# A change to a kernel

A Trainium2 kernel in raw Bass. Each change is traced through the code before it is run; then its result is given, and at the end why.

## The inputs

From the reference program:

~~~python
kernel_name = 'mk_gps_d1_gnn_r8_09e7db'
~~~

The reference program's inputs, by name, type and shape:

~~~text
x: float32 [6250, 512]
src: int32 [100000]
dst: int32 [100000]
L0_gnn_W_src: float32 [512, 512]
L0_gnn_b_src: float32 [512]
L0_gnn_W_dst: float32 [512, 512]
L0_gnn_b_dst: float32 [512]
L0_gnn_W_val: float32 [512, 512]
L0_gnn_b_val: float32 [512]
L0_gnn_attn_l: float32 [8, 64]
L0_gnn_attn_r: float32 [8, 64]
L0_mix_Wq: float32 [512, 512]
L0_mix_Wk: float32 [512, 512]
L0_mix_Wv: float32 [512, 512]
L0_mix_Wo: float32 [512, 512]
L0_mix_omega_q: float32 [64, 64]
L0_mix_omega_k: float32 [64, 64]
L0_ffn_gate_w: float32 [1, 512, 8]
L0_ffn_experts: float32 [8, 512, 512]
~~~

## The kernel

This version passes the check below. Parts that the changes do not touch are left out, as marked.

~~~python
import concourse.bass as bass
from concourse import mybir
from contextlib import ExitStack
FP32 = mybir.dt.float32
INT32 = mybir.dt.int32
BF16 = mybir.dt.bfloat16
ALU = mybir.AluOpType
ACT = mybir.ActivationFunctionType
AX = mybir.AxisListType
N, D = 6250, 512
E = 100000
H, F = 8, 64
P = 125
T = N // P
ET = E // P
KC = D // 128
GT = 2 * P
G = N // GT
C = H // 2
NCH = 16
CL = E // NCH
CT = CL // P
X = 8
CAP = N // X
SLOT = 112
XT = 7
XR = SLOT * XT
# ... lines 28 to 34 stand in the diff
FAR = -1.0e30
BITS = 30
SINK = 8
SCALE = F ** -0.5
class Steps:
    def __init__(self, eng, sem, passed=None):
        self.passed = passed
        self.eng, self.sem, self.base, self.n, self.i, self.per = eng, sem, 0, 0, 0, 0
    def loop(self, i, per):
        if self.per == 0:
            self.base += self.n
        self.n, self.i, self.per = 0, i, per
    def end(self, trips):
        assert self.n == self.per, (self.n, self.per)
        self.base, self.n, self.i, self.per = self.base + trips * self.per, 0, 0, 0
    def done(self, ins, apart=False):
        self.n += 1
        ins.then_inc(self.sem, 1)
        self.eng.wait_ge(self.sem, self.i * self.per + self.base + self.n)
        if apart:
            self.eng.sem_inc(self.passed, 1)
def trips(eng, n, trip):
    trip(0)
    with eng.Fori(1, n) as i:
        trip(i)
def staggered(eng, step, steps=None):
# ... lines 61 to 72 left out
def gps_layer(nc, x, srcT, dstT, dst, W_src, b_src, W_dst, b_dst, W_val, b_val, attn_l, attn_r,
              Wq, Wk, Wv, Wo, omega_q, omega_k, gate_w, experts, out):
    ctx = ExitStack()
    with ctx:
        def sb(name, shape, dt=FP32):
            return ctx.enter_context(nc.sbuf_tensor(name, shape, dt))
        def sem(name):
            return ctx.enter_context(nc.semaphore(name))
        def dram(name, shape):
            return nc.dram_tensor(name, shape, FP32, kind="Internal").ap()
        el_tab = dram("el_tab", (N, H))
        er_tab = dram("er_tab", (N, H))
# ... lines 85 to 90 stand in the diff
        R1 = sb("R1", [128, 26024])
        R2 = sb("R2", [128, 16384])
        xnT_all = R1[:, 0:KC * N].rearrange("p (k n) -> p k n", k=KC)
        scan_d = R1[:, 0:CL]
        scan_e = R1[:, CL:2 * CL]
        scan_m = R1[:, 2 * CL:3 * CL]
        scan_p = R1[:, 3 * CL:4 * CL + 1]
        acc = R1[0:P, 0:T * D].rearrange("p (t n) -> p t n", t=T)
        accd = R1[0:P, T * D:T * D + T * H].rearrange("p (t h) -> p t h", t=T)
        EW = R2[0:P, 0:ET * H].rearrange("p (t h) -> p t h", h=H)
        WS = [R2[:, 6400 + 2048 * i:8448 + 2048 * i].rearrange("p (k n) -> p k n", k=KC) for i in range(4)]
# ... lines 102 to 108 stand in the diff
        s_prod = R1[:, 4096:6144].rearrange("p (k n) -> p k n", k=KC)
        s_al = R1[:, 6144:6656]
        s_ar = R1[:, 6656:7168]
        s_bs = R1[:, 7168:7680]
        s_bd = R1[:, 7680:8192]
# ... lines 114 to 120 stand in the diff
        halves = sb("halves", [128, 128])
        before = sb("before", [128, 128])
        omk = sb("omk", [128, 128])
        omq = sb("omq", [128, 128])
        half2 = sb("half2", [128, 2])
# ... lines 126 to 128 left out
        gw = sb("gw", [128, KC, X])
        eps = sb("eps", [128, 1])
        kvb = R1[:, 25000:25512].rearrange("p (c n) -> p c n", c=C)
        kob = R1[:, 25512:26024].rearrange("p (c n) -> p c n", c=C)
# ... lines 133 to 139 stand in the diff
        xn = [wk(2048 + 1024 * b, 1024).rearrange("p (j n) -> p j n", j=2) for b in range(2)]
        elr_sb = wk(4096, 32).rearrange("p (j n) -> p j n", j=2)
        st6 = wk(4128, 12).rearrange("p (j n) -> p j n", j=2)
# ... lines 143 to 160 left out
        cand = wk(0, 64).rearrange("p (k c) -> p k c", k=NCH)
        candv = wk(64, 32)
        ends = wk(96, 4)
        cfl = wk(100, 2)
# ... lines 165 to 179 left out
        slot_s = sb("slot_s", [P, T], INT32)
        slot_g = sb("slot_g", [P, T], INT32)
        rcnt = sb("rcnt", [P, T])
        noff = sb("noff", [P, T])
        tb = [sb(f"tb{i}", [P, T]) for i in range(3)]
        sm = sb("sm", [P, 8, X])
        smi = sb("smi", [P, 4, X], INT32)
# ... lines 187 to 190 left out
        xf = [R1[0:P, 3072 + D * (NF + s):3584 + D * (NF + s)] for s in range(NF)]
        ps = ctx.enter_context(nc.psum_tensor("ps", [128, 8, 512], FP32))
        def two(b, rows=128):
# ... lines 194 to 210 stand in the diff
        xT_loaded = [sem(f"xT_loaded{b}") for b in range(2)]
        val_written = [sem(f"val_written{j}") for j in range(2)]
        xm_in = [sem(f"xm_in{j}") for j in range(2)]
        xm_out = [sem(f"xm_out{j}") for j in range(2)]
        logits_in = [sem(f"logits_in{h_}") for h_ in range(2)]
# ... lines 216 to 221 left out
        def rows(tab, t):
            return tab[bass.ds(t * P, P), :]
        block = ctx.enter_context(nc.Block())
        @block.sync
        def _(sp_):
# ... lines 227 to 233 left out
            with nc.allow_non_contiguous_dma(reason="small"):
                eng.dma_start(gw[:, :, :], gate_w.rearrange("o (k p) e -> p (o k) e", p=128)).then_inc(S["omega_params"], 16)
            def load_x(g, b, used):
                if used is not None:
                    eng.wait_ge(S["xn_ready"], used)
                for j in range(2):
                    eng.dma_start(x_in[b][0:P, j, :], rows(x, 2 * g + j)).then_inc(x_loaded[b], 16)
# ... lines 241 to 254 stand in the diff
            eng.dma_start(w_vg, W_val.rearrange(wv4, p=128)).then_inc(S["val_params"], 16)
            for w_, m_ in ((w_k, Wk), (w_v, Wv), (w_q, Wq)):
                eng.dma_start(w_, m_.rearrange(wv4, p=128)).then_inc(S["proj_params"], 16)
            eng.wait_ge(S["consts_ready"], 1)
# ... lines 259 to 264 stand in the diff
            eng.wait_ge(S["elr_written"], 32 * G)
            def load_xT(g, b, used):
                if used is not None:
                    eng.wait_ge(S["v_psum"], used)
                eng.dma_start(xT[b], xnT_all[:, :, bass.ds(g * GT, GT)]).then_inc(xT_loaded[b], 16)
# ... lines 270 to 274 left out
            def trip(i):
                load_xT(2 * i + 1, 1, 4 * i)
                store_val(2 * i, 0)
                load_xT(2 * i + 2, 0, 4 * i + 2)
                store_val(2 * i + 1, 1)
            trips(eng, G // 2, trip)
# ... lines 281 to 286 stand in the diff
                    eng.dma_start(xm[0:P, j, :], rows(x, 2 * g + j)).then_inc(xm_in[j], 16)
                for j in range(2):
                    eng.wait_ge(S["xm_ready"], 2 * g + j + 1)
                    eng.dma_start(rows(xm_tab, 2 * g + j), xm[0:P, j, :]).then_inc(xm_out[j], 16)
# ... lines 291 to 306 left out
                eng.sem_inc(S["sp_passed"], 1)
# ... lines 308 to 336 left out
            def trip(i):
                load_xs(2 * i + 1, 1, 2 * i)
                store_y(2 * i, 0)
                load_xs(2 * i + 2, 0, 2 * i + 1)
                store_y(2 * i + 1, 1)
# ... lines 342 to 346 left out
            def trip(i):
                for s in range(NF):
                    eng.wait_ge(out_done[s], 16 * i)
                    eng.dma_start(xf[s], rows(x1_tab, NF * i + s)).then_inc(xf_loaded[s], 16)
                for s in range(NF):
                    eng.wait_ge(S["out_ready"], NF * i + s + 1)
                    eng.dma_start(rows(out, NF * i + s), xf[s]).then_inc(out_done[s], 16)
# ... lines 354 to 357 left out
        def _(eng):
            st = Steps(eng, S["pool_step"], S["pool_passed"])
            for t_ in (omk, omq):
                st.done(eng.memset(t_[:, :], 0.0))
            eng.sem_inc(S["consts_ready"], 1)
# ... lines 363 to 368 left out
            st.done(eng.affine_select(out=ident[:, :], in_=ident[:, :], compare_op=ALU.not_equal, fill=1.0, base=0,
                                      pattern=[[-1, 128]], channel_multiplier=1))
            st.done(eng.affine_select(out=before[:, :], in_=before[:, :], compare_op=ALU.is_ge, fill=1.0, base=0,
                                      pattern=[[-1, 128]], channel_multiplier=1))
            for r in range(2):
# ... lines 374 to 416 stand in the diff
            st.done(eng.memset(one125[:, :], float(P)))
            st.done(eng.memset(zrow[:, :], 0.0))
            st.done(eng.iota(thr[:, :], pattern=[[0, 1]], base=P, channel_multiplier=P, allow_small_or_imprecise_dtypes=True))
            st.done(eng.iota(sm[:, 4, :], pattern=[[XR, X]], base=0, channel_multiplier=0, allow_small_or_imprecise_dtypes=True))
# ... lines 421 to 436 stand in the diff
                for s in range(4 * q, 4 * q + 4):
                    eng.indirect_dma_start(out=ring[:, s, :], out_offset=None, in_=val_tab[:, :],
                                           in_offset=bass.IndirectOffsetOnAxis(ap=vidx[:, s:s + 1], axis=0))\
                        .then_inc(gathered[q], 16)
            def report(q, n):
# ... lines 442 to 447 stand in the diff
                    if q >= 2:
# ... lines 449 to 458 stand in the diff
                eng.indirect_dma_start(out=xs_tab[:, :], out_offset=bass.IndirectOffsetOnAxis(ap=slot_s[:, t:t + 1], axis=0),
                                       in_=acc[:, t, :], in_offset=None,
                                       bounds_check=ROWS - 1, oob_is_err=False).then_inc(S["scattered"], 16)
# ... lines 462 to 464 left out
            for t in range(T):
                if t >= NF:
                    eng.wait_ge(S["out_ready"], t - NF + 1)
                eng.indirect_dma_start(out=yg[t % NF], out_offset=None, in_=y_tab[:, :],
                                       in_offset=bass.IndirectOffsetOnAxis(ap=slot_g[:, t:t + 1], axis=0))\
                    .then_inc(yg_loaded[t % NF], 16)
        @block.tensor
        def _(pe):
            pe.sem_inc(S["tile_free"], RING)
            pe.sem_inc(S["onehot_free"], 2)
            pe.sem_inc(S["acc_free"], 2)
# ... lines 476 to 497 left out
            def trip(i):
                turn(2 * i, 0, 2 * i - 1)
                logits(2 * i - 1, 1)
                turn(2 * i + 1, 1, 2 * i)
                logits(2 * i, 0)
# ... lines 503 to 512 left out
            def group(g, b, u):
# ... lines 514 to 553 left out
                for c in range(C):
                    last = mm(chunk(0, c, 0, GT), omq[:, :], ts3[:, c, :])
                last.then_inc(S["fq_psum"], 1)
                pe.wait_ge(S["vg_read"], 2 * g + 2)
                for c in range(C):
                    last = mm(chunk(2, c, 0, GT), halves[:, :], ts23[:, c, :])
                last.then_inc(S["lq_psum"], 1)
            def trip(i):
                group(2 * i, 0, i)
                group(2 * i + 1, 1, i)
            trips(pe, G // 2, trip)
            group(G - 1, 0, G // 2)
# ... lines 566 to 602 stand in the diff
                hi = pe.value_load(hi_tab[0:1, bass.ds(c + 1, 1)], min_val=0, max_val=ET // 2 - 1)
                a = c % 2
                pe.wait_ge(S["acc_free"], c + 1)
                o512 = ps[0:P, bass.ds(2 * a, 1), :].rearrange("p a n -> p (a n)")
# ... lines 607 to 616 left out
                            m.then_inc(S["tile_free"], 1)
# ... lines 618 to 643 left out
            def trip(i):
                pe.wait_ge(S["col_ready"], i + 1)
                mm(ps[0:P, 0, 0:X], ones[0:P, 0:P], sm[:, 0, :]).then_inc(S["col_psum"], 1)
            trips(pe, SINK, trip)
            def trip(i):
                pe.wait_ge(S["cnt_ready"], i + 1)
                mm(ps[0:P, 1, 0:X], ones[0:P, 0:P], sm[:, 1, :]).then_inc(S["cnt_psum"], 1)
# ... lines 651 to 668 left out
            def trip(i):
                for m in range(2 * XT):
                    routed(i * 2 * XT + m, m % 2, 2 * i + m // XT)
            trips(pe, X // 2, trip)
        @block.scalar
        def _(act):
            st = Steps(act, S["act_step"])
# ... lines 676 to 701 left out
            def group(g):
# ... lines 703 to 718 left out
                fn(ts2, two(0), ACT.Square, scale=SCALE).then_inc(S["qt_copied"], 1)
                v_copy(1)
                act.wait_ge(S["fq_read"], g + 1)
                fn(ts, ts, ACT.Exp).then_inc(S["qexp_done"], 1)
                act.wait_ge(S["lq_read"], g + 1)
                fn(ts2, ts2, ACT.Exp, scale=-0.5).then_inc(S["qexp_done"], 1)
# ... lines 725 to 738 stand in the diff
                    fn(absd[s][0:P, :], iota_f[0:P, :], ACT.Abs, bias=negdst[:, bass.ds(2 * u + s, 1)]).then_inc(S["act_step"], 1)
                    act.wait_ge(S["act_step"], k2 + c + 1)
                    act.wait_ge(S["onehot_free"], k2 + 1)
                    fn(onehot[s][0:P, :], absd[s][0:P, :], ACT.Relu, scale=-1.0, bias=1.0).then_inc(S["onehot_ready"], 1)
# ... lines 743 to 778 left out
            def trip(i):
                for s in range(2):
                    n = 2 * i + s
                    act.wait_ge(S["xs_transposed"], n + 1)
                    act.wait_ge(S["y_psum"], n)
                    fn(xsT[s], ps[:, 4 + s, 0:KC * SLOT], ACT.Copy).then_inc(S["xsT_copied"], 1)
            trips(act, X * XT // 2, trip)
        @block.vector
        def _(v):
            st = Steps(v, S["dve_step"], S["dve_passed"])
# ... lines 789 to 795 left out
            v.sem_inc(S["welr_ready"], 1)
# ... lines 797 to 806 left out
            def add_bias(g):
                v.wait_ge(S["elr_psum"], g + 1)
                v.wait_ge(S["elr_written"], 32 * g)
                v.tensor_tensor(out=elr_sb[0:P, :, :], in0=ps[0:P, 4, 0:32].rearrange("p (j n) -> p j n", j=2),
                                in1=belr[:, :].unsqueeze(1).to_broadcast([P, 2, 2 * H]), op=ALU.add).then_inc(S["elr_ready"], 1)
            def trip(i):
                st.loop(i, 8)
                for b in range(2):
                    v.wait_ge(S["xn_transposed"], 4 * i)
# ... lines 816 to 823 stand in the diff
            add_bias(G - 1)
            v.wait_ge(S["elr_written"], 32 * G)
            v.wait_ge(S["elr_psum"], G)
            for b in range(2):
                v.wait_ge(xT_kept[b], 16 * (G // 2 + 1 - b))
            v.memset(vext[:, :, :, 128:129], 1.0).then_inc(S["v_ones"], 1)
# ... lines 830 to 836 left out
                    v.tensor_tensor(out=vout[:, j, :], in0=ps[0:P, 2, :], in1=bval[:, :], op=ALU.add).then_inc(S["vg_read"], 1)
# ... lines 838 to 841 left out
                    v.tensor_scalar(phi[0:P, j, :], ps[0:P, 4, :], FCLAMP, None, ALU.min).then_inc(S["fk_read"], 1)
                    v.tensor_scalar(nk[0:P, j, :], ps[0:P, 7, 0:H], EPS_PHI * EPS_PHI, None, ALU.max).then_inc(S["fk_read"], 1)
# ... lines 844 to 852 left out
                v.tensor_tensor(out=kvacc[:, :, :], in0=kvacc[:, :, :], in1=ps[:, 5:7, 0:258], op=ALU.add).then_inc(S["kv_added"], 1)
                v.wait_ge(S["fq_psum"], g + 1)
                v.tensor_scalar(ts, two(0), FCLAMP, None, ALU.min).then_inc(S["fq_read"], 1)
                v.wait_ge(S["lq_psum"], g + 1)
                v.tensor_scalar(ts2, two(2), EPS_PHI * EPS_PHI, None, ALU.max).then_inc(S["lq_read"], 1)
                v.wait_ge(S["qexp_done"], 2 * g + 2)
                st.done(v.tensor_scalar(ts2, ts2, EPS_PHI, None, ALU.max))
                v.tensor_tensor(out=xnT_all[:, :, bass.ds(g * GT, GT)], in0=ts3, in1=ts23, op=ALU.mult).then_inc(S["phiq_ready"], 1)
            trips(v, G, trip)
            st.end(G)
            v.wait_ge(S["kv_added"], G)
            kv4 = kvacc[:, :, :].rearrange("p b (q n) -> p (b q) n", n=129)
            for r in range(2):
                h_ = slice(F * r, F * r + F)
                for c in range(C):
# ... lines 868 to 921 stand in the diff
            st.done(v.tensor_reduce(out=cnt[0:T, 0:1], in_=cmp[0:T, :], axis=AX.X, op=ALU.add))
            st.done(v.tensor_scalar(cnt[0:T, 1:2], cnt[0:T, 0:1], -1.0, 0.0, ALU.add, ALU.max))
            v.sem_inc(S["cmp_ready"], 1)
            v.wait_ge(S["hi_psum"], 1)
# ... lines 926 to 933 stand in the diff
                    r3 = ring[:, bass.ds((2 * u + s) % RING, 1), :].rearrange("p a (h f) -> p (a h) f", h=H)
                    w_ = EW[:, bass.ds(2 * u + s, 1), :].rearrange("p a h -> p (a h)").unsqueeze(2).to_broadcast([P, H, F])
                    v.tensor_tensor(out=r3, in0=r3, in1=w_, op=ALU.mult).then_inc(S["msg_ready"], 1)
# ... lines 937 to 944 left out
                v.tensor_scalar(gK[:, bass.ds(t * X, X)], ps[0:P, 6, 0:X], 1e-10, None, ALU.max).then_inc(S["gate_read"], 1)
# ... lines 946 to 963 left out
                v.tensor_tensor(out=slot_of(t), in0=slot_of(t), in1=a1, op=ALU.add).then_inc(S["x1_ready"], 1)
                v.wait_ge(S["x1_ready"], t + 1)
                v.sem_inc(S["dve_passed"], 1)
# ... lines 967 to 992 left out
            def trip(i):
                st.loop(i, 6)
                st.done(v.tensor_tensor(out=te(gB), in0=te(gK), in1=over_e(sa[:, :]), op=ALU.mult))
                st.done(v.tensor_reduce(out=sm[:, 0, :], in_=et(gB), axis=AX.X, op=ALU.add))
                v.sem_inc(S["col_ready"], 1)
                v.wait_ge(S["col_psum"], i + 1)
                st.done(v.reciprocal(sm[:, 2, :], ps[0:P, 0, 0:X]))
                st.done(v.tensor_tensor(out=te(gB), in0=te(gK), in1=over_t(sm[:, 2, :]), op=ALU.mult))
                st.done(v.tensor_reduce(out=sr[:, :], in_=te(gB), axis=AX.X, op=ALU.add))
                st.done(v.reciprocal(sa[:, :], sr[:, :]))
# ... lines 1003 to 1008 left out
            def trip(i):
                st.loop(i, 6)
                st.done(v.tensor_tensor(out=trial, in0=cur, in1=bit, op=ALU.bitwise_or))
                st.done(v.tensor_tensor(out=te(sel), in0=te(gA), in1=over_t(trial.bitcast(FP32)), op=ALU.is_ge))
                st.done(v.tensor_reduce(out=sm[:, 1, :], in_=et(sel), axis=AX.X, op=ALU.add))
                v.sem_inc(S["cnt_ready"], 1)
                v.wait_ge(S["cnt_psum"], i + 1)
                st.done(v.scalar_tensor_tensor(out=hit, in0=ps[0:P, 1, 0:X], scalar=float(CAP), in1=bit, op0=ALU.is_ge, op1=ALU.mult))
                st.done(v.tensor_tensor(out=cur, in0=cur, in1=hit, op=ALU.bitwise_or))
                st.done(v.tensor_scalar(bit, bit, 0.5, None, ALU.mult))
# ... lines 1019 to 1024 left out
            v.sem_inc(S["cnt_ready"], 1)
# ... lines 1026 to 1031 left out
                v.sem_inc(S["pre_ready"], 1)
# ... lines 1033 to 1058 left out
            v.sem_inc(S["slots_ready"], 1)
            def trip(i):
                for s in range(2):
                    n = 2 * i + s
                    v.wait_ge(S["y_psum"], n + 1)
                    v.wait_ge(y_out[s], 16 * i)
                    v.tensor_copy(ys[s], ps[0:SLOT, 6 + s, :]).then_inc(S["y_ready"], 1)
            trips(v, X * XT // 2, trip)
            def trip(i):
                for s in range(NF):
                    v.wait_ge(yg_loaded[s], 16 * (i + 1))
                    v.wait_ge(xf_loaded[s], 16 * (i + 1))
                    v.scalar_tensor_tensor(out=xf[s], in0=yg[s], scalar=rcnt[:, bass.ds(NF * i + s, 1)], in1=xf[s], op0=ALU.mult, op1=ALU.add)\
                        .then_inc(S["out_ready"], 1)
# ... lines 1073 to 1094 left out
~~~

## The check

Each version is built for the chip and then run in the instruction-level simulator with its race detector on. The run must end, and the outputs must be finite and agree with the reference within bounds. A version can fail by a data race, a semaphore race, a deadlock, NaN or inf, wrong values, a read of memory that it has not written, or a refusal by the build. The simulator fills memory that was never written with NaN and refuses most reads of bytes that still belong to an earlier tile. The race detector takes semaphore waits and drains, with what follows from them, as order. Queue order serves between TensorE's matmuls and transposes, except in the row-tile case below; on another engine it does not order a compute instruction's write after an earlier compute instruction's read, whatever the distance. It also counts as data races, when nothing orders them, two engines on one PSUM bank and 32-partition quadrant, reads included; two matmuls from different row tiles of one tiling mode into one bank and quadrant; and two Pool instructions in which different Q7 cores both read or both write the same 16 partitions, the cores being counted from each operand's start partition. A wait on an engine's compute instruction covers its earlier compute instructions. Most reads of SBUF or PSUM bytes last written under another tensor's name are refused, padding included.

## Change 1, to the kernel above

~~~diff
--- before.py
+++ after.py
@@ -28,7 +28,11 @@
 ROWS = X * XR
 RING = 16
 NF = 5
-HR = 8
+HR = 10
+TOPS = 25
+MIDS = ET // TOPS
+TB = 4
+NB = -(-CT // TB)
 EPS_LN = 1e-5
 EPS_PHI = 1e-8
 FCLAMP = 50.0
@@ -85,6 +89,8 @@
         val_tab = dram("val_tab", (N, D))
         xm_tab = dram("xm_tab", (N, D))
         x1_tab = dram("x1_tab", (N, D))
+        er_starts = dram("er_starts", (E, H))
+        start_tab = dram("start_tab", (P, T))
         ends_tab = dram("ends_tab", (128, 4))
         xs_tab = dram("xs_tab", (ROWS, D))
         y_tab = dram("y_tab", (ROWS + 1, D))
@@ -102,7 +108,12 @@
         w_vg, w_k, w_v, w_q = WS
         w_o = WS[0]
         ring = R2[0:P, 6400:6400 + RING * D].rearrange("p (s n) -> p s n", s=RING)
-        EL = R2[0:P, 8448:8448 + ET * H].rearrange("p (g c h) -> p g c h", c=NCH, h=H)
+        ELP = R2[0:P, 0:ET * H].rearrange("p (g c h) -> p g c h", c=NCH, h=H)
+        ert = R2[0:P, 8448:8448 + ET * H].rearrange("p (g c h) -> p g c h", c=NCH, h=H)
+        scan_x = R2[:, 8448:8448 + CL]
+        tops = R2[0:P, 14592:14592 + ET].bitcast(INT32)
+        cthr = R2[0:P, 15400:15415]
+        look = R2[0:P, 0:ET * H]
         exp_w = R2[:, 0:X * KC * D].rearrange("p (e k n) -> p e k n", e=X, k=KC)
         s_wsrc = R1[:, 0:2048].rearrange("p (k n) -> p k n", k=KC)
         s_wdst = R1[:, 2048:4096].rearrange("p (k n) -> p k n", k=KC)
@@ -114,7 +125,7 @@
         src_i = sb("src_i", [P, ET], INT32)
         dst_i = sb("dst_i", [P, ET], INT32)
         negdst = sb("negdst", [P, ET])
-        pidx = sb("pidx", [P, 2, 2, HR], INT32)
+        pidx = sb("pidx", [P, 2, HR], INT32)
         vidx = sb("vidx", [P, RING], INT32)
         ident = sb("ident", [128, 128])
         ones = sb("ones", [128, 128])
@@ -133,7 +144,7 @@
         kvacc = sb("kvacc", [128, 2, 258])
         hi_tab = sb("hi_tab", [1, T + 1], INT32)
         work = sb("work", [128, 6400])
-        pring = work[:, 6072:6328][0:P, :].rearrange("p (a b n) -> p a b n", a=2, b=2)
+        pring = work[0:P, 6072:6072 + 2 * HR * H].rearrange("p (a n) -> p a n", a=2)
         def wk(a, n):
             return work[:, a:a + n]
         x_in = [wk(1024 * b, 1024).rearrange("p (j n) -> p j n", j=2) for b in range(2)]
@@ -194,17 +205,18 @@
             return ps[0:rows, b:b + 2, 0:500]
         def chunk(b, k, lo, n, rows=128):
             return ps[0:rows, b + k // 2, (k % 2) * GT + lo:(k % 2) * GT + lo + n]
-        names = """elr_params omega_params xn_ready xnT_ready idx_loaded val_params proj_params consts_ready elr_psum
-            elr_written v_psum vg_read lq_psum wo_loaded xm_ready wo_psum attn_ready dst_loaded ends_ready
-            ends_written segmax_ready sp_passed xm_back x1_ready x1_kept xn2_ready block_summed experts_loaded
-            scattered xs_transposed y_ready out_ready pool_step pool_passed elr_ready logits_added iota_ready
-            zero_written zeros_ready seg_b_read tile_free vals_ready slots_ready xn2_kept onehot_free acc_free
-            welr_ready xn_transposed v_ones fq_read kt_psum lq_read vg_psum v_copied fk_read fk_psum kt_copied
-            qt_psum phi_ready kv_added kv_psum qt_copied fq_psum kvb_ready phiq_ready qkv_psum edge_logits
-            seg_t_copied seg_t_psum seg_b_psum negdst_ready f_psum cmp_ready hi_psum hi_ready weights_ready
-            msg_ready onehot_ready xT6_ready gate_read gate_psum xn2_transposed col_ready col_psum cnt_ready
-            cnt_psum pre_ready pre_psum xsT_copied y_psum act_step var_ready std_ready kexp_done qexp_done
-            dve_step dve_passed dve_misc""".split()
+        names = """elr_params omega_params xn_ready xnT_ready elr_ready elr_written idx_loaded val_params proj_params
+            consts_ready elr_psum v_psum vg_read lq_psum wo_loaded er_started ert_loaded xm_ready wo_psum
+            attn_ready dst_loaded ends_ready ends_written segmax_ready sp_passed xm_back x1_ready x1_kept
+            xn2_ready block_summed experts_loaded scattered xs_transposed y_ready out_ready pool_step
+            pool_passed tops_loaded node_ready row_ready looked_up starts_moved er_back logits_kept iota_ready
+            zero_written weights_kept tile_free vals_ready slots_ready xn2_kept onehot_free acc_free welr_ready
+            xn_transposed v_ones fq_read kt_psum lq_read vg_psum v_copied fk_read fk_psum kt_copied qt_psum
+            phi_ready kv_added kv_psum qt_copied fq_psum kvb_ready phiq_ready qkv_psum seg_t_psum negdst_ready
+            f_psum cmp_ready hi_psum weights_ready weights_psum hi_ready msg_ready onehot_ready xT6_ready
+            gate_read gate_psum xn2_transposed col_ready col_psum cnt_ready cnt_psum pre_ready pre_psum
+            xsT_copied y_psum act_step var_ready std_ready kexp_done qexp_done el_t_copied dst_read er_t_copied
+            shifted dve_step dve_passed dve_misc""".split()
         S = {n: sem(n) for n in names}
         x_loaded = [sem(f"x_loaded{b}") for b in range(2)]
         xT_kept = [sem(f"xT_kept{b}") for b in range(2)]
@@ -241,14 +253,22 @@
             def keep_xT(g, b):
                 eng.wait_ge(S["xnT_ready"], g + 1)
                 eng.dma_start(xnT_all[:, :, bass.ds(g * GT, GT)], xT13[b]).then_inc(xT_kept[b], 16)
+            el_v = el_tab.rearrange("(t p) h -> p t h", p=P)
+            er_v = er_tab.rearrange("(t p) h -> p t h", p=P)
+            def store_logits(g):
+                eng.wait_ge(S["elr_ready"], g + 1)
+                eng.dma_start(el_v[:, bass.ds(2 * g, 2), :], elr_sb[0:P, :, 0:H]).then_inc(S["elr_written"], 16)
+                eng.dma_start(er_v[:, bass.ds(2 * g, 2), :], elr_sb[0:P, :, H:2 * H]).then_inc(S["elr_written"], 16)
             load_x(0, 0, None)
             def trip(i):
                 load_x(2 * i + 1, 1, 4 * i)
                 keep_xT(2 * i, 0)
+                if not isinstance(i, int):
+                    store_logits(2 * i - 1)
                 load_x(2 * i + 2, 0, 4 * i + 2)
                 keep_xT(2 * i + 1, 1)
-            trips(eng, G // 2, trip)
-            keep_xT(G - 1, 0)
+                store_logits(2 * i)
+            trip(0)
             eng.dma_start(src_i[:, :], srcT).then_inc(S["idx_loaded"], 16)
             eng.dma_start(dst_i[:, :], dstT).then_inc(S["idx_loaded"], 16)
             eng.dma_start(bval[:, :], b_val.partition_broadcast(P)).then_inc(S["val_params"], 16)
@@ -259,6 +279,12 @@
             for o_, m_ in ((omk, omega_k), (omq, omega_q)):
                 for r in range(2):
                     eng.dma_start(o_[F * r:F * r + F, F * r:F * r + F], m_).then_inc(S["omega_params"], 16)
+            with nc.allow_non_contiguous_dma(reason="32-byte rows"):
+                with eng.Fori(1, G // 2) as i:
+                    trip(i)
+                keep_xT(G - 1, 0)
+                store_logits(G - 2)
+                store_logits(G - 1)
             for b in range(2):
                 eng.wait_ge(xT_kept[b], 16 * (G // 2 + 1 - b))
             eng.wait_ge(S["elr_psum"], G)
@@ -281,6 +307,10 @@
             store_val(G - 1, 0)
             eng.wait_ge(S["lq_psum"], G)
             eng.dma_start(w_o, Wo.rearrange(wv4, p=128)).then_inc(S["wo_loaded"], 16)
+            for j in range(2):
+                eng.wait_ge(val_written[j], 16 * G)
+            eng.wait_ge(S["er_started"], 16 * (T + 1))
+            eng.dma_start(R2[0:P, 8448:8448 + ET * H], er_starts.rearrange("(p r) h -> p (r h)", p=P)).then_inc(S["ert_loaded"], 16)
             def trip(g):
                 for j in range(2):
                     eng.wait_ge(xm_out[j], 16 * g)
@@ -374,43 +404,72 @@
                 st.done(eng.memset(halves[F * r:F * r + F, F * r:F * r + F], 1.0))
                 st.done(eng.memset(half2[F * r:F * r + F, r:r + 1], 1.0))
             eng.sem_inc(S["consts_ready"], 1)
-            el_v = el_tab.rearrange("(t p) h -> p t h", p=P)
-            er_v = er_tab.rearrange("(t p) h -> p t h", p=P)
-            with nc.allow_non_contiguous_dma(reason="32-byte rows"):
-                def trip(g):
-                    eng.wait_ge(S["elr_ready"], g + 1)
-                    eng.dma_start(el_v[:, bass.ds(2 * g, 2), :], elr_sb[0:P, :, 0:H]).then_inc(S["elr_written"], 16)
-                    eng.dma_start(er_v[:, bass.ds(2 * g, 2), :], elr_sb[0:P, :, H:2 * H]).then_inc(S["elr_written"], 16)
-                trips(eng, G, trip)
+            node, start, nxt = noff[:, :], tb[0][:, :], tb[1][:, :]
+            eng.dma_start(tops, dstT[0, :].partition_broadcast(P)).then_inc(S["tops_loaded"], 16)
+            st.done(eng.memset(look, 0.0))
+            eng.dma_start(er_starts.rearrange("(p r) h -> p (r h)", p=P), look).then_inc(S["tops_loaded"], 16)
+            st.done(eng.iota(node, pattern=[[P, T]], base=0, channel_multiplier=1, allow_small_or_imprecise_dtypes=True))
+            st.done(eng.memset(nxt, float(E)))
+            st.done(eng.iota(cthr, pattern=[[CL, NCH - 1]], base=CL, channel_multiplier=0, allow_small_or_imprecise_dtypes=True))
+            eng.sem_inc(S["node_ready"], 1)
+            for n, tab_ in enumerate((dstT[0:1, :].rearrange("o (a b) -> (o a) b", b=MIDS), dst.rearrange("(a b) -> a b", b=P))):
+                w_ = tab_.shape[1]
+                eng.wait_ge(S["row_ready"], n + 1)
+                for t in range(T):
+                    eng.indirect_dma_start(out=look[:, w_ * t:w_ * t + w_].bitcast(INT32), out_offset=None, in_=tab_,
+                                           in_offset=bass.IndirectOffsetOnAxis(ap=slot_g[:, t:t + 1], axis=0)).then_inc(S["looked_up"], 16)
+            eng.wait_ge(S["row_ready"], 3)
+            eng.dma_start(start_tab, start).then_inc(S["starts_moved"], 16)
+            eng.wait_ge(S["starts_moved"], 16)
+            eng.dma_start(nxt[0:P - 1, :], start_tab[1:P, :]).then_inc(S["starts_moved"], 16)
+            eng.dma_start(nxt[P - 1:P, 0:T - 1], start_tab[0:1, 1:T]).then_inc(S["starts_moved"], 16)
+            eng.wait_ge(S["row_ready"], 4)
             eng.wait_ge(S["elr_written"], 32 * G)
+            with nc.allow_non_contiguous_dma(reason="32-byte rows, and the first edge of every chunk"):
+                eng.dma_start(look[:, 0:T * H].rearrange("p (t h) -> p t h", h=H), er_tab.rearrange("(t p) h -> p t h", p=P))\
+                    .then_inc(S["er_back"], 16)
+                eng.dma_start(smi[0:NCH, 0, 0:1], dst.rearrange("(c r) -> c r", c=NCH)[:, 0:1]).then_inc(S["er_back"], 16)
+            eng.wait_ge(S["er_back"], 32)
+            eng.indirect_dma_start(out=sm[0:NCH, 0, :], out_offset=None, in_=er_tab[:, :],
+                                   in_offset=bass.IndirectOffsetOnAxis(ap=smi[0:NCH, 0, 0:1], axis=0)).then_inc(S["er_back"], 16)
+            for t in range(T):
+                eng.indirect_dma_start(out=er_starts[:, :], out_offset=bass.IndirectOffsetOnAxis(ap=slot_s[:, t:t + 1], axis=0),
+                                       in_=look[:, t * H:t * H + H], in_offset=None,
+                                       bounds_check=E - 1, oob_is_err=False).then_inc(S["er_started"], 16)
+            eng.wait_ge(S["er_back"], 48)
+            eng.wait_ge(S["er_started"], 16 * T)
+            eng.dma_start(er_starts[0:NCH, :], sm[0:NCH, 0, :]).then_inc(S["er_started"], 16)
             eng.wait_ge(S["idx_loaded"], 32)
             for b in range(2):
                 eng.wait_ge(xT_kept[b], 16 * (G // 2 + 1 - b))
-            def gather_logits(first, h_):
-                for tab_i, ix in ((src_i, 0), (dst_i, 1)):
-                    st.done(eng.tensor_copy(pidx[:, h_, ix, :], tab_i[:, bass.ds(first, HR)]), apart=True)
+            BC = CT // HR
+            def gather_logits(i, b):
+                h_ = b % 2
+                st.done(eng.tensor_copy(pidx[:, h_, :], src_i[:, bass.ds((2 * BC * i + b) * HR, HR)]), apart=True)
                 for q in range(HR):
-                    for tab_, ix in ((el_tab, 0), (er_tab, 1)):
-                        eng.indirect_dma_start(out=pring[:, h_, ix, q * H:q * H + H], out_offset=None, in_=tab_[:, :],
-                                               in_offset=bass.IndirectOffsetOnAxis(ap=pidx[:, h_, ix, q:q + 1], axis=0))\
-                            .then_inc(logits_in[h_], 16)
-            def add_logits(first, h_):
-                st.done(eng.tensor_tensor(out=EW[:, bass.ds(first, HR), :].rearrange("p t h -> p (t h)"), in0=pring[:, h_, 0, :],
-                                          in1=pring[:, h_, 1, :], op=ALU.add))
-            for h_ in range(2):
-                gather_logits(h_ * HR, h_)
-            st.n -= 6
-            with eng.Fori(1, ET // (2 * HR)) as i:
-                st.loop(i, 6)
-                for h_ in range(2):
-                    eng.wait_ge(logits_in[h_], 32 * HR * i)
-                    add_logits(2 * HR * (i - 1) + h_ * HR, h_)
-                    gather_logits(2 * HR * i + h_ * HR, h_)
-            st.end(ET // (2 * HR))
-            for h_ in range(2):
-                eng.wait_ge(logits_in[h_], 32 * HR * (ET // (2 * HR)))
-                add_logits(ET - 2 * HR + h_ * HR, h_)
-            eng.sem_inc(S["logits_added"], 1)
+                    eng.indirect_dma_start(out=pring[:, h_, q * H:q * H + H], out_offset=None, in_=el_tab[:, :],
+                                           in_offset=bass.IndirectOffsetOnAxis(ap=pidx[:, h_, q:q + 1], axis=0))\
+                        .then_inc(logits_in[h_], 16)
+            def keep_logits(i, b):
+                g0 = (b % BC) * HR
+                st.done(eng.tensor_copy(ELP[:, g0:g0 + HR, bass.ds(2 * i + b // BC, 1), :].rearrange("p g c h -> p g (c h)"),
+                                        pring[:, b % 2, :].rearrange("p (g h) -> p g h", h=H)))
+            def trip(i):
+                for b in range(2 * BC):
+                    if b >= 2 or not isinstance(i, int):
+                        eng.wait_ge(logits_in[b % 2], 16 * HR * (BC * i + b // 2))
+                        keep_logits(i, b - 2)
+                    gather_logits(i, b)
+            trip(0)
+            st.n -= 4 * BC
+            with eng.Fori(1, NCH // 2) as i:
+                st.loop(i, 4 * BC)
+                trip(i)
+            st.end(NCH // 2)
+            for b in range(2):
+                eng.wait_ge(logits_in[b], 16 * HR * BC * NCH // 2)
+                keep_logits(NCH // 2, b - 2)
+            eng.sem_inc(S["logits_kept"], 1)
             eng.wait_ge(S["xm_ready"], 2 * G)
             eng.wait_ge(S["wo_psum"], 2 * G)
             st.done(eng.iota(iota_f[0:P, :], pattern=[[1, P]], base=0, channel_multiplier=0, allow_small_or_imprecise_dtypes=True))
@@ -421,16 +480,11 @@
             st.done(eng.iota(noff[:, :], pattern=[[P, T]], base=ROWS, channel_multiplier=1, allow_small_or_imprecise_dtypes=True))
             eng.sem_inc(S["iota_ready"], 1)
             zb = zrow[0:P, :]
-            def trip(t):
-                eng.dma_start(rows(xs_tab, t), zb).then_inc(S["zero_written"], 16)
-            trips(eng, T, trip)
             eng.dma_start(xs_tab[N:ROWS, :], zb[0:ROWS - N, :]).then_inc(S["zero_written"], 16)
             eng.dma_start(y_tab[ROWS:ROWS + 1, :], zb[0:1, :]).then_inc(S["zero_written"], 16)
-            eng.wait_ge(S["zero_written"], 16 * (T + 2))
-            eng.sem_inc(S["zeros_ready"], 1)
             for j in range(2):
                 eng.wait_ge(val_written[j], 16 * G)
-            eng.wait_ge(S["seg_b_read"], CT)
+            eng.wait_ge(S["weights_kept"], NB)
             def quarter(i, q):
                 eng.wait_ge(S["tile_free"], RING * i + 4 * q + 4)
                 st.done(eng.tensor_copy(vidx[:, 4 * q:4 * q + 4], src_i[:, bass.ds(RING * i + 4 * q, 4)]), apart=True)
@@ -442,6 +496,7 @@
                 eng.wait_ge(gathered[q], 64 * n)
                 eng.sem_inc(S["vals_ready"], 4)
             def trip(i):
+                eng.dma_start(rows(xs_tab, i), zb).then_inc(S["zero_written"], 16)
                 st.loop(i, 4)
                 for q in range(4):
                     quarter(i, q)
@@ -449,10 +504,12 @@
                         report(q - 2, i + 1)
                     elif not isinstance(i, int):
                         report(q + 2, i)
-            trips(eng, ET // RING, trip)
-            st.end(ET // RING)
+            assert ET // RING == T
+            trips(eng, T, trip)
+            st.end(T)
             for q in range(2, 4):
                 report(q, ET // RING)
+            eng.wait_ge(S["zero_written"], 16 * (T + 2))
             eng.wait_ge(S["slots_ready"], 1)
             eng.wait_ge(S["xn2_kept"], T)
             for t in range(T):
@@ -566,37 +623,51 @@
             pe.wait_ge(S["kvb_ready"], 8)
             pe.wait_ge(S["phiq_ready"], G)
             pe.wait_ge(S["wo_loaded"], 16)
-            def trip(g):
+            def attention(g):
                 pe.wait_ge(S["attn_ready"], g)
                 for c in range(C):
                     mm(chunk(0, c, 0, GT), kvb[:, c, :], xnT_all[:, c, bass.ds(g * GT, GT)])
                 for c in range(C):
                     last = mm(chunk(2, c, 0, GT), kob[:, c, :], xnT_all[:, c, bass.ds(g * GT, GT)])
                 last.then_inc(S["qkv_psum"], 1)
+            def output(g):
                 pe.wait_ge(S["attn_ready"], g + 1)
-                for j in range(2):
-                    pe.wait_ge(S["xm_ready"], 2 * g)
+                pe.wait_ge(S["xm_ready"], 2 * g)
+                for j in range(2):
                     for c in range(C):
                         last = mm(ps[0:P, 4 + j, :], attnT3[:, c, j * P:j * P + P], w_o[:, c, :], c == 0, c == C - 1)
                     last.then_inc(S["wo_psum"], 1)
-            trips(pe, G, trip)
-            pe.wait_ge(S["edge_logits"], NCH)
-            for g in range(CT):
-                if g >= 2:
-                    pe.wait_ge(S["seg_t_copied"], g - 1)
-                pe.transpose(ps[:, g % 2, 0:P], EL[:, g, :, :].rearrange("p c h -> p (c h)"), ident[0:P, 0:P]).then_inc(S["seg_t_psum"], 1)
-            pe.wait_ge(S["segmax_ready"], 1)
-            for g in range(CT):
-                if g >= 2:
-                    pe.wait_ge(S["seg_b_read"], g - 1)
-                pe.transpose(ps[0:P, 2 + g % 2, 0:128], scan_e[:, g * P:g * P + P], ident[:, :]).then_inc(S["seg_b_psum"], 1)
+            attention(0)
+            attention(1)
+            output(0)
+            with pe.Fori(2, G) as g:
+                attention(g)
+                output(g - 1)
+            output(G - 1)
+            pe.wait_ge(S["logits_kept"], 1)
+            pe.wait_ge(S["ert_loaded"], 16)
+            for first, tab_, b0, copied in ((0, ELP, 0, "el_t_copied"), (NB, ert, 2, "er_t_copied")):
+                for k in range(NB):
+                    if k >= 2:
+                        pe.wait_ge(S[copied], k - 1)
+                    for g in range(TB * k, min(TB * k + TB, CT)):
+                        last = pe.transpose(ps[:, b0 + k % 2, (g % TB) * P:(g % TB) * P + P], tab_[:, g, :, :].rearrange("p c h -> p (c h)"),
+                                            ident[0:P, 0:P])
+                    last.then_inc(S["seg_t_psum"], 1)
             pe.wait_ge(S["negdst_ready"], 1)
             pe.wait_ge(S["iota_ready"], 1)
             mm(ps[0:T, 4, 0:ET // 2], ones[0:1, 0:T], negdst[0:1, :].rearrange("p (u s) -> p u s", s=2)[:, :, 0]).then_inc(S["f_psum"], 1)
             pe.wait_ge(S["cmp_ready"], 1)
             mm(ps[0:1, 5, 0:T], cnt[0:T, 1:2], ident[0:T, 0:T]).then_inc(S["hi_psum"], 1)
+            for k in range(NB):
+                pe.wait_ge(S["weights_ready"], k + 1)
+                if k >= 2:
+                    pe.wait_ge(S["weights_kept"], k - 1)
+                for g in range(TB * k, min(TB * k + TB, CT)):
+                    last = pe.transpose(ps[0:P, 6 + k % 2, (g % TB) * 128:(g % TB) * 128 + 128], scan_x[:, g * P:g * P + P], ident[:, :])
+                last.then_inc(S["weights_psum"], 1)
             pe.wait_ge(S["hi_ready"], 1)
-            pe.wait_ge(S["weights_ready"], 1)
+            pe.wait_ge(S["weights_kept"], NB)
             zb16 = zrow.bitcast(BF16)
             def block_sums(c):
                 lo = pe.value_load(hi_tab[0:1, bass.ds(c, 1)], min_val=0, max_val=ET // 2 - 1)
@@ -725,14 +796,22 @@
             def trip(g):
                 group(g)
             trips(act, G, trip)
-            for g in range(CT):
-                act.wait_ge(S["seg_t_psum"], g + 1)
-                fn(scan_e[:, g * P:g * P + P], ps[:, g % 2, 0:P], ACT.Copy).then_inc(S["seg_t_copied"], 1)
-            act.wait_ge(S["seg_b_read"], CT)
-            fn(EW, EW, ACT.Exp).then_inc(S["weights_ready"], 1)
+            for k in range(NB):
+                act.wait_ge(S["seg_t_psum"], k + 1)
+                n = min(TB, CT - TB * k) * P
+                fn(scan_e[:, TB * k * P:TB * k * P + n], ps[:, k % 2, 0:n], ACT.Copy).then_inc(S["el_t_copied"], 1)
+            act.wait_ge(S["dst_read"], 1)
+            m3 = scan_m.rearrange("q (p g) -> q g p", g=CT)
+            for k in range(NB):
+                act.wait_ge(S["seg_t_psum"], NB + k + 1)
+                n = min(TB, CT - TB * k)
+                fn(m3[:, TB * k:TB * k + n, :], ps[:, 2 + k % 2, 0:n * P].rearrange("q (g p) -> q g p", g=n), ACT.Copy).then_inc(S["er_t_copied"], 1)
+            for k in range(NB):
+                act.wait_ge(S["shifted"], k + 1)
+                x_ = scan_x[:, TB * k * P:min(TB * k * P + TB * P, CL)]
+                fn(x_, x_, ACT.Exp).then_inc(S["weights_ready"], 1)
             act.wait_ge(S["iota_ready"], 1)
             act.wait_ge(S["hi_ready"], 1)
-            act.wait_ge(S["weights_ready"], 1)
             def onehots(u, c):
                 for s in range(2):
                     k2 = 2 * (u + c) + s
@@ -816,8 +895,53 @@
                     norm(2 * i + b, b, i)
                     if b == 1 or not isinstance(i, int):
                         add_bias(2 * i + b - 1)
-            trips(v, G // 2, trip)
-            st.end(G // 2)
+            node, start, nxt, tmp = noff[:, :], tb[0][:, :], tb[1][:, :], tb[2][:, :]
+            def below(row, n, out_):
+                l3 = look[:, 0:T * n].rearrange("p (t n) -> p t n", n=n)
+                st.done(v.tensor_tensor(out=l3, in0=row, in1=node.unsqueeze(2).to_broadcast([P, T, n]), op=ALU.is_lt))
+                st.done(v.tensor_reduce(out=out_, in_=l3, axis=AX.X, op=ALU.add))
+            def look_at(n):
+                return look[:, 0:T * n].bitcast(INT32).rearrange("p (t n) -> p t n", n=n)
+            def first_top():
+                v.wait_ge(S["node_ready"], 1)
+                v.wait_ge(S["tops_loaded"], 32)
+                top_row = tops.rearrange("p (a b) -> p a b", b=MIDS)[:, :, 0]
+                below(top_row.unsqueeze(1).to_broadcast([P, T, TOPS]), TOPS, start)
+                st.done(v.tensor_scalar(start, start, -1.0, 0.0, ALU.add, ALU.max))
+                st.done(v.tensor_copy(slot_g[:, :], start))
+                v.sem_inc(S["row_ready"], 1)
+            def first_tile():
+                v.wait_ge(S["looked_up"], 16 * T)
+                below(look_at(MIDS), MIDS, tmp)
+                st.done(v.scalar_tensor_tensor(out=start, in0=start, scalar=float(MIDS), in1=tmp, op0=ALU.mult, op1=ALU.add))
+                st.done(v.tensor_scalar(start, start, -1.0, 0.0, ALU.add, ALU.max))
+                st.done(v.tensor_copy(slot_g[:, :], start))
+                v.sem_inc(S["row_ready"], 1)
+            def first_edge():
+                v.wait_ge(S["looked_up"], 32 * T)
+                below(look_at(P), P, tmp)
+                st.done(v.scalar_tensor_tensor(out=start, in0=start, scalar=float(P), in1=tmp, op0=ALU.mult, op1=ALU.add))
+                v.sem_inc(S["row_ready"], 1)
+            def first_row():
+                c3 = look[:, 0:T * (NCH - 1)].rearrange("p (t n) -> p t n", n=NCH - 1)
+                st.done(v.tensor_tensor(out=c3, in0=start.unsqueeze(2).to_broadcast([P, T, NCH - 1]),
+                                        in1=cthr.unsqueeze(1).to_broadcast([P, T, NCH - 1]), op=ALU.is_ge))
+                st.done(v.tensor_reduce(out=tmp, in_=c3, axis=AX.X, op=ALU.add))
+                v.wait_ge(S["starts_moved"], 48)
+                st.done(v.tensor_tensor(out=nxt, in0=start, in1=nxt, op=ALU.is_lt))
+                st.done(v.tensor_scalar(start, start, float(NCH), float(-E), ALU.mult, ALU.add))
+                st.done(v.scalar_tensor_tensor(out=start, in0=tmp, scalar=float(1 - NCH * CL), in1=start, op0=ALU.mult, op1=ALU.add))
+                st.done(v.tensor_tensor(out=start, in0=start, in1=nxt, op=ALU.mult))
+                st.done(v.tensor_scalar(slot_s[:, :], start, float(E), None, ALU.add))
+                v.sem_inc(S["row_ready"], 1)
+            trip(0)
+            first_top()
+            for step_, lo_, hi_ in ((first_tile, 1, 5), (first_edge, 5, 9), (first_row, 9, G // 2)):
+                st.n -= 8 * lo_
+                with v.Fori(lo_, hi_) as i:
+                    trip(i)
+                st.end(hi_)
+                step_()
             v.wait_ge(S["xn_transposed"], 2 * G - 2)
             norm(G - 1, 0, G // 2)
             add_bias(G - 2)
@@ -868,54 +992,45 @@
                     v.tensor_copy(kob[h_, c, h_], kv4[h_, c, 128:129].to_broadcast([F, F])).then_inc(S["dve_misc"], 1)
                 v.tensor_copy(kvb[h_, :, h_], kv4[h_, :, h_]).then_inc(S["kvb_ready"], 4)
             v.wait_ge(S["dve_misc"], 2 * C)
-            def trip(g):
-                st.loop(g, 1)
+            def divide(g):
                 v.wait_ge(S["qkv_psum"], g + 1)
                 st.done(v.reciprocal(rq.rearrange("p (b n) -> p b n", b=2), two(2)))
                 v.wait_ge(S["wo_psum"], 2 * g)
                 v.tensor_tensor(out=attnT.rearrange("p (b n) -> p b n", b=2), in0=two(0), in1=rq.rearrange("p (b n) -> p b n", b=2), op=ALU.mult)\
                     .then_inc(S["attn_ready"], 1)
+            def add_x(g):
                 for j in range(2):
                     v.wait_ge(S["wo_psum"], 2 * g + j + 1)
                     v.wait_ge(xm_in[j], 16 * (g + 1))
                     v.tensor_tensor(out=xm[0:P, j, :], in0=xm[0:P, j, :], in1=ps[0:P, 4 + j, :], op=ALU.add).then_inc(S["xm_ready"], 1)
-            trips(v, G, trip)
+            divide(0)
+            st.n -= 1
+            with v.Fori(1, G) as g:
+                st.loop(g, 1)
+                divide(g)
+                add_x(g - 1)
             st.end(G)
+            add_x(G - 1)
             v.wait_ge(S["idx_loaded"], 32)
             st.done(v.tensor_scalar(negdst[:, :], dst_i[:, :], -1.0, None, ALU.mult))
             v.sem_inc(S["negdst_ready"], 1)
             v.wait_ge(S["dst_loaded"], 16 * NCH)
             st.done(v.tensor_copy(scan_d, scan_m.bitcast(INT32)))
-            st.done(v.memset(scan_p[:, 0:1], FAR))
+            v.sem_inc(S["dst_read"], 1)
+            st.done(v.tensor_tensor(out=scan_p[:, 1:CL], in0=scan_d[:, 1:CL], in1=scan_d[:, 0:CL - 1], op=ALU.is_equal))
+            st.done(v.memset(scan_p[:, 0:1], 0.0))
+            v.wait_ge(S["er_t_copied"], NB)
+            st.done(v.tensor_tensor_scan(out=scan_x, data0=scan_p[:, 0:CL], data1=scan_m, initial=0.0, op0=ALU.mult, op1=ALU.add))
+            v.wait_ge(S["el_t_copied"], NB)
+            st.done(v.tensor_tensor(out=scan_x, in0=scan_x, in1=scan_e, op=ALU.add))
+            st.done(v.scalar_tensor_tensor(out=scan_x, in0=scan_x, scalar=0.2, in1=scan_x, op0=ALU.mult, op1=ALU.max))
+            st.done(v.tensor_scalar(scan_p[:, 0:CL], scan_p[:, 0:CL], -1.0, -FAR, ALU.add, ALU.mult))
             st.done(v.memset(scan_p[:, CL:CL + 1], FAR))
-            st.done(v.tensor_tensor(out=scan_p[:, 1:CL], in0=scan_d[:, 1:CL], in1=scan_d[:, 0:CL - 1], op=ALU.not_equal))
-            st.done(v.tensor_scalar(scan_p[:, 1:CL], scan_p[:, 1:CL], FAR, None, ALU.mult))
-            v.wait_ge(S["logits_added"], 1)
-            for c in range(NCH):
-                e_ = EW[:, c * CT:(c + 1) * CT, :]
-                v.scalar_tensor_tensor(out=EL[:, :, c, :], in0=e_, scalar=0.2, in1=e_, op0=ALU.mult, op1=ALU.max)\
-                    .then_inc(S["edge_logits"], 1)
-            v.wait_ge(S["seg_t_copied"], CT)
-            st.done(v.tensor_tensor_scan(out=scan_m, data0=scan_p[:, 0:CL], data1=scan_e, initial=FAR, op0=ALU.add, op1=ALU.max))
+            st.done(v.tensor_tensor_scan(out=scan_m, data0=scan_p[:, 0:CL], data1=scan_x, initial=FAR, op0=ALU.add, op1=ALU.max))
             st.done(v.tensor_tensor_scan(out=rev(scan_e), data0=rev(scan_p[:, 1:CL + 1]), data1=rev(scan_m), initial=FAR, op0=ALU.add, op1=ALU.max))
             for c_, s_ in ((0, scan_d[:, 0:1]), (1, scan_e[:, 0:1]), (2, scan_d[:, CL - 1:CL]), (3, scan_m[:, CL - 1:CL])):
                 st.done(v.tensor_copy(ends[:, c_:c_ + 1], s_))
             v.sem_inc(S["ends_ready"], 1)
-            v.wait_ge(S["ends_written"], 16 * (NCH + 1))
-            cd = cand.rearrange("p k (a b) -> p (k a) b", b=2)
-            for side, edge in ((0, scan_d[:, 0:1]), (1, scan_d[:, CL - 1:CL])):
-                st.done(v.tensor_scalar(candv, cd[:, :, 0], edge, FAR, ALU.not_equal, ALU.mult))
-                st.done(v.tensor_tensor(out=candv, in0=candv, in1=cd[:, :, 1], op=ALU.add))
-                st.done(v.tensor_reduce(out=cfl[:, side:side + 1], in_=candv, axis=AX.X, op=ALU.max))
-                st.done(v.tensor_scalar(scan_m, scan_d, edge, FAR, ALU.not_equal, ALU.mult))
-                st.done(v.scalar_tensor_tensor(out=scan_e, in0=scan_m, scalar=cfl[:, side:side + 1], in1=scan_e, op0=ALU.add, op1=ALU.max))
-            v.sem_inc(S["segmax_ready"], 1)
-            v.wait_ge(S["edge_logits"], NCH)
-            ew_v = EW.rearrange("p (c g) h -> p g c h", c=NCH)
-            for g in range(CT):
-                v.wait_ge(S["seg_b_psum"], g + 1)
-                v.tensor_tensor(out=ew_v[:, g, :, :], in0=EL[:, g, :, :], in1=ps[0:P, 2 + g % 2, 0:128].rearrange("p (c h) -> p c h", h=H),
-                                op=ALU.subtract).then_inc(S["seg_b_read"], 1)
             v.wait_ge(S["f_psum"], 1)
             v.wait_ge(S["iota_ready"], 1)
             st.done(v.tensor_scalar(cmp[0:T, :], ps[0:T, 4, 0:ET // 2], thr[0:T, :], 0.0, ALU.add, ALU.is_gt))
@@ -926,8 +1041,26 @@
             st.done(v.memset(hi_tab[0:1, 0:1], 0))
             st.done(v.tensor_copy(hi_tab[0:1, 1:T + 1], ps[0:1, 5, 0:T]))
             v.sem_inc(S["hi_ready"], 1)
-            v.wait_ge(S["weights_ready"], 1)
-            v.wait_ge(S["zeros_ready"], 1)
+            v.wait_ge(S["ends_written"], 16 * (NCH + 1))
+            cd = cand.rearrange("p k (a b) -> p (k a) b", b=2)
+            for side, edge in ((0, scan_d[:, 0:1]), (1, scan_d[:, CL - 1:CL])):
+                st.done(v.tensor_scalar(candv, cd[:, :, 0], edge, FAR, ALU.not_equal, ALU.mult))
+                st.done(v.tensor_tensor(out=candv, in0=candv, in1=cd[:, :, 1], op=ALU.add))
+                st.done(v.tensor_reduce(out=cfl[:, side:side + 1], in_=candv, axis=AX.X, op=ALU.max))
+                st.done(v.tensor_scalar(scan_m, scan_d, edge, FAR, ALU.not_equal, ALU.mult))
+                st.done(v.scalar_tensor_tensor(out=scan_e, in0=scan_m, scalar=cfl[:, side:side + 1], in1=scan_e, op0=ALU.add, op1=ALU.max))
+            v.sem_inc(S["segmax_ready"], 1)
+            for k in range(NB):
+                lo_, hi_ = TB * k * P, min(TB * k * P + TB * P, CL)
+                v.tensor_tensor(out=scan_x[:, lo_:hi_], in0=scan_x[:, lo_:hi_], in1=scan_e[:, lo_:hi_], op=ALU.subtract)\
+                    .then_inc(S["shifted"], 1)
+            ew_v = EW.rearrange("p (c g) h -> p g c h", c=NCH)
+            for k in range(NB):
+                v.wait_ge(S["weights_psum"], k + 1)
+                n = min(TB, CT - TB * k)
+                v.tensor_copy(ew_v[:, TB * k:TB * k + n, :, :], ps[0:P, 6 + k % 2, 0:n * 128].rearrange("p (g c h) -> p g c h", g=n, c=NCH))\
+                    .then_inc(S["weights_kept"], 1)
+            v.wait_ge(S["weights_kept"], NB)
             def messages(u):
                 for s in range(2):
                     v.wait_ge(S["vals_ready"], 2 * u + s + 1)
~~~

### Trace

1. The diff, hunk by hunk.
   - Constants: HR 10, TOPS 25, MIDS 32, TB 4, NB 13.
   - DRAM gains `er_starts` and `start_tab`.
   - R2 gains `ELP`, `look`, `ert`, `scan_x`, `tops`, `cthr`. `pidx` and `pring` shrink, and the semaphore list changes.
   - SP takes over the logit stores and loads `ert`.
   - Pool searches for each node's first edge, scatters er rows, gathers only el for each edge, and zeroes the first N rows of `xs_tab` inside the ring loop.
   - PE pipelines attention one group ahead. Transposes are packed four to a bank, in banks 0-3 and 6-7.
   - ACT copies el and er, and applies Exp per block.
   - DVE splits the layer-norm loop around `first_top`, `first_tile`, `first_edge`, `first_row`, pipelines divide/add_x, and reworks the scans.

2. R2 layout. `look` and `ELP` are columns 0-6399, w_o is 6400-8447, `ert` is 8448-14847, `scan_x` is 8448-14697, `tops` is 14592-15391, `cthr` is 15400-15414. Can the `ert` load hit live weights or `tops`? SP waits `lq_psum` G, so w_k, w_v and w_q have been read. `er_started` 16*51 follows `row_ready` 4, hence the only read of `tops`. No overlap is live.

3. SP stores. Can they deadlock with `add_bias`? For i=1, SP runs load 3, keep 2, store 1, load 4, keep 3, store 2. DVE runs norm 2, add_bias 1, norm 3, add_bias 2. add_bias(2) waits `elr_written` 64, that is stores 0 and 1. Store 1 needs `elr_ready` 2 from add_bias(1), which comes earlier on DVE. Load 4 needs only norm 2. The chain moves.

4. Pool's el gather. BC = 5. At b=0, i=1, `keep_logits(1,-2)` gives g0 = 30 and chunk 1, which is batch 8. The wait is 16*10*5 = 800, five same-parity batches: 0, 2, 4, 6, 8. The last two keeps wait 6400 and write chunk 15. Pool's counter: `trip(0)` calls no `st.loop` and adds 8 + 10 = 18 to n, then `st.n -= 20`. The first `st.loop(1, 20)` finds per equal to 0 and folds n into base, so its first wait is 20 + n0 - 2 + 1 = n0 + 19. The arithmetic agrees.

5. Row formula. With 16 rows per position, start becomes 16*start - E + c*(1 - 100000). Times nonempty plus E, this is 16*r + c, or E for an empty node, which the bounds check drops. `ert` holds row p*800 + g*16 + c, and ACT puts it at column p*50 + g. The indices match, and every magnitude stays below 2^24.

6. PE/DVE attention. PE order is A0, A1, O0, A2, O1; DVE order is D0, D1, X0, D2, X1. D2 needs `wo_psum` 4 from O1, which needs `xm_ready` 2 from X0, already issued. Is rq rewritten under its reader? D1's reciprocal waits `qkv_psum` 2, and A1 had waited `attn_ready` 1, the completion of the multiply that read rq. Counter: `divide(0)` calls no `st.loop`, then `st.n -= 1`, and per is 0, so the first loop folds n. At g=1 the wait is 1 + n0 + 1, which is right.

7. The DVE layer-norm split needs the same counter check. Here `def trip(i): st.loop(i, 8)` is inside the trip, so `trip(0)` itself calls it. Let B be base plus the earlier n.
   - `st.loop(0, 8)`: per was 0, so base = B, n = 0, per = 8. After the trip, n = 8 and B + 8 increments have been issued.
   - `first_top()`: `below` has two `done` calls, then a tensor_scalar and a tensor_copy. n reaches 12, with waits B+9 to B+12, all correct. The true count is B + 12.
   - `st.n -= 8 * 1` leaves n = 4.
   - `with v.Fori(1, 5)` traces `st.loop(i, 8)`. Its fold is guarded by `if self.per == 0`, but per is still 8. The 4 is not added to base; n becomes 0.
   - The first step of trip i=1 raises `dve_step` to B + 13, while its wait is 1*8 + B + 1 = B + 9, already reached inside `first_top`.

8. Does anything restore the four? The printed tail of `trip` has no `end` call. `st.end(5)` asserts n == per, which is 8 == 8 and passes, then sets base to B + 40. The true count after trip 4 is B + 12 + 32 = B + 44. For the ranges 5-9 and 9-12, per is 0 at the first `st.loop`, so those folds work, but they keep the deficit. Every later DVE `done` therefore waits for the value four steps back.

9. Consequence in printed lines. In `first_tile`, `below(look_at(MIDS), MIDS, tmp)` writes l3 by tensor_tensor as increment B + 45, with wait B + 41. The tensor_reduce then reads l3, with no other wait between them. The Trainium skill, VectorE page, says the DRAIN does not make a same-engine read-after-write safe and that AWS's compiler treats one as needing a semaphore. The one present is satisfied four counted steps early. `v.sem_inc(S["row_ready"], 1)` after the copy into `slot_g` can likewise fire before that copy has completed, while Pool reads `slot_g` as indices. Layer norm's own chain in trips 1-4 has short waits too, though its body is among the lines left out.

10. Could this be a semaphore race instead? `dve_step` is raised by DVE in order, and the waits are merely too low, so no wait is ambiguous. What is unordered is the memory.

11. Remaining places. el transposes in banks 0-1 start after `attn_ready` G, er transposes in 2-3 likewise, with reuse gated by the copied counts. Banks 6-7 are gated by `weights_kept`. Ring gathers wait for `weights_kept` 13, after the last read of `scan_x`. `zeros_ready` is gone, but Pool waits `zero_written` before scattering. Where zrow and cmp live is left out.

12. Weighing. Layout, indices and cross-engine ordering hold in the printed code. The lost count of four is certain on every schedule and leaves DVE write-then-read pairs unordered from the first staged loop onward. The forecast is a data race reported early, before any value comparison.

Verdict before the run: it fails with a data race (chance of passing: 5 in 100).

### Result

The version was refused by the build.

~~~text
ValueError: This dma_start needs 1251 read and 1251 write descriptors per DMA engine (5 in use): one per contiguous run of the last dimension, plus one for the semaphore. On the nc.gpsimd queue each engine's descriptor ring holds 1023 (dynamic_dma_scratch_size / 16 - 1). Split it into several dma_starts, or make the runs longer. It runs on the largest number of engines, up to 16, that divides the size of the outermost dimension of size > 1 in both out and in_ (their shapes follow, out first): a multiple of 16 in both uses them all. Too many descriptors (out, then in_) for APs R2 and er_tab with shapes [125, 50, 8] and [125, 50, 8]; aps [[16384, 125], [8, 50], [1, 8]] and [[8, 125], [1000, 50], [1, 8]]
  line 1225, in kernel: gps_layer(nc, *args)
  line 387, in gps_layer: @block.gpsimd
  line 429, in _: eng.dma_start(look[:, 0:T * H].rearrange("p (t h) -> p t h", h=H), er_tab.rearrange("(t p) h -> p t h", p=P))\
~~~

## Trying a fix

The message refuses the Pool load of `er_tab` into `look`: 1251 descriptors per engine, where the `nc.gpsimd` ring holds 1023. Both shapes are [125, 50, 8]. The largest number up to 16 dividing 125 is 5, so each engine carries 25 partitions of 50 runs of eight elements, 1250, plus one for the semaphore. Change 1 added this load as one `dma_start`. Kept on Pool's queue with this ring, the load needs at most 1022 runs per engine: two halves of T give 626 each, and both `er_back` waits rise by 16. Splitting keeps the load on Pool, in its present order. No other printed Pool load has so many runs. The refusal also hid step 7's lost count of four; `st.end(1)` after DVE's `trip(0)` closes trip 0, so that `first_top` is counted.

~~~diff
--- before.py
+++ after.py
@@ -427,8 +427,10 @@
             eng.wait_ge(S["elr_written"], 32 * G)
             with nc.allow_non_contiguous_dma(reason="32-byte rows, and the first edge of every chunk"):
-                eng.dma_start(look[:, 0:T * H].rearrange("p (t h) -> p t h", h=H), er_tab.rearrange("(t p) h -> p t h", p=P))\
-                    .then_inc(S["er_back"], 16)
+                er_v = er_tab.rearrange("(t p) h -> p t h", p=P)
+                for lo in range(0, T, T // 2):
+                    eng.dma_start(look[:, lo * H:(lo + T // 2) * H].rearrange("p (t h) -> p t h", h=H), er_v[:, lo:lo + T // 2, :])\
+                        .then_inc(S["er_back"], 16)
                 eng.dma_start(smi[0:NCH, 0, 0:1], dst.rearrange("(c r) -> c r", c=NCH)[:, 0:1]).then_inc(S["er_back"], 16)
-            eng.wait_ge(S["er_back"], 32)
+            eng.wait_ge(S["er_back"], 48)
             eng.indirect_dma_start(out=sm[0:NCH, 0, :], out_offset=None, in_=er_tab[:, :],
                                    in_offset=bass.IndirectOffsetOnAxis(ap=smi[0:NCH, 0, 0:1], axis=0)).then_inc(S["er_back"], 16)
@@ -437,5 +439,5 @@
                                        in_=look[:, t * H:t * H + H], in_offset=None,
                                        bounds_check=E - 1, oob_is_err=False).then_inc(S["er_started"], 16)
-            eng.wait_ge(S["er_back"], 48)
+            eng.wait_ge(S["er_back"], 64)
             eng.wait_ge(S["er_started"], 16 * T)
             eng.dma_start(er_starts[0:NCH, :], sm[0:NCH, 0, :]).then_inc(S["er_started"], 16)
@@ -936,4 +938,5 @@
                 v.sem_inc(S["row_ready"], 1)
             trip(0)
+            st.end(1)
             first_top()
             for step_, lo_, hi_ in ((first_tile, 1, 5), (first_edge, 5, 9), (first_row, 9, G // 2)):
~~~

Each half needs 626 descriptors, under 1023, and the waits of 48 and 64 count three and four transfers. With `st.end(1)`, the first `Fori` folds 4 - 8 into a base of B + 8, so trip 1 first waits B + 13, the true count, and `st.end(5)` leaves B + 44. A remaining risk is that the build had stopped inside Pool's block, before the TensorE, ScalarE and VectorE blocks, so refusals or races may still show. A pass is somewhat more likely than not. Chance of passing: 66 in 100.

The patched version passed the check.

The run confirms that the split load builds and that the version passes; it was not run on a chip. The patch cures the fault and keeps every part of the change, only issuing one transfer more. The cause's "626 each" is 625 runs plus the semaphore's descriptor. The load could instead move to SP's queue with its waits. `st.end(1)` rests on arithmetic, as no run tested it alone. That `trip(0)` takes eight counted steps rests on lines left out, though the assertion in `end` held when the patched version was built.

## Why change 1 failed

A DMA on the Pool queue has to fit each engine's descriptor ring. The Trainium skill's page on debugging hangs lists the same limit in general form, too many descriptors for the carveout on the Pool queue. `allow_non_contiguous_dma` does not lift it. Before the change, Pool's stores through `el_v` and `er_v` took `bass.ds(2 * g, 2)`, 250 runs at a time, which is 51 descriptors per engine.

On a chip. The build refuses this version, so no program exists and nothing reaches a chip.

The trace in hindsight. No step counted the descriptors of the read-back of `er_tab` into `look`. Steps 3 to 5 followed waits, counters and row indices, and step 11 closed the rest; the transfer was taken to be buildable.

The count in steps 7 and 8 holds on recounting, and the patched version mends it with `st.end(1)`. Whether the failing version would have raced there, as step 9 argues, was not run: no version was run with the load split and the count left short. Step 12 erred in forecasting a race report, since a refusal by the build precedes any. Its clause that cross-engine ordering holds also goes against step 9, by which `row_ready` can be raised before the copy into `slot_g` has completed.

To carry over. When a change adds or reshapes a plain `dma_start` on the Pool queue with several contiguous runs per partition, as here, count contiguous runs of the last dimension divided by the largest number up to 16 that divides the outermost dimension of size above 1 on both sides, plus one, and hold it against the descriptor ring before tracing semaphores.
